# A change to a kernel

A Trainium2 kernel in raw Bass. Each change is traced through the code before it is run; then its result is given, and at the end why.

## The inputs

From the reference program:

~~~python
kernel_name = 'mk_gnn_resnorm_d1_gnn_r8_fc685f'
_drawn_inputs = setup_inputs
def setup_inputs(seed: int=0):
    np.random.seed(seed)
    _w = jnp.asarray
    def _rec_inputs():
        import jax
        import jax.numpy as jnp
        _gk = jax.random.key(seed)
        x = -8.776e-05 + 1 * jax.random.normal(jax.random.fold_in(_gk, 1), (6250, 512), jnp.float32)
        src = jax.random.randint(jax.random.fold_in(_gk, 2), (100000,), 0, 6250, jnp.int32)
        dst = jax.random.randint(jax.random.fold_in(_gk, 3), (100000,), 0, 6250, jnp.int32)
        _o = jnp.argsort(dst, stable=True)
        src = src[_o]
        dst = dst[_o]
        return (x, src, dst)
    x, src, dst = _rec_inputs()
    def _L0_gnn_setup():
        import jax, jax.numpy as jnp
        import numpy as np
        N_NODES = 1250
        N_EDGES = 20000
        D_IN = 512
        D_HID = 1024
        key = jax.random.key(seed)
        ks = jax.random.split(key, 8)
        feat = jax.random.normal(ks[0], (N_NODES, D_IN), dtype=jnp.float32)
        W1 = jax.random.normal(ks[1], (D_IN, D_HID), dtype=jnp.float32) * (1.0 / np.sqrt(D_IN))
        b1 = jnp.zeros((D_HID,), dtype=jnp.float32)
        W2 = jax.random.normal(ks[2], (D_HID, D_IN), dtype=jnp.float32) * (1.0 / np.sqrt(D_HID))
        b2 = jnp.zeros((D_IN,), dtype=jnp.float32)
        eps = jnp.zeros((1,), dtype=jnp.float32)
        src = jax.random.randint(ks[3], (N_EDGES,), 0, N_NODES, dtype=jnp.int32)
        dst = jax.random.randint(ks[4], (N_EDGES,), 0, N_NODES, dtype=jnp.int32)
        return {'feat': feat, 'W1': W1, 'b1': b1, 'W2': W2, 'b2': b2, 'eps': eps, 'src': src, 'dst': dst}
    _L0_gnn_all = _L0_gnn_setup()
    _L0_gnn_in = {k: v for k, v in _L0_gnn_all.items() if k in ('W1', 'b1', 'W2', 'b2', 'eps')}
    del _L0_gnn_all
    return {'x': x, 'src': src, 'dst': dst, 'L0_gnn_W1': _L0_gnn_in['W1'], 'L0_gnn_b1': _L0_gnn_in['b1'], 'L0_gnn_W2': _L0_gnn_in['W2'], 'L0_gnn_b2': _L0_gnn_in['b2'], 'L0_gnn_eps': _L0_gnn_in['eps']}
def setup_inputs(seed=0):
    import zlib
    import numpy as np
    out = dict(_drawn_inputs(seed))
    spreads = {'L0_gnn_b1': (0.0, 0.392), 'L0_gnn_b2': (0.0, 0.27)}
    factors = {}
    for name, (base, spread) in spreads.items():
        noise = np.random.default_rng([zlib.crc32(name.encode()), seed]).standard_normal(out[name].shape)
        drawn = base * np.exp(spread * noise) if base else spread * noise
        out[name] = jnp.asarray(drawn.astype(out[name].dtype))
    for name, factor in factors.items():
        out[name] = (out[name] * factor).astype(out[name].dtype)
    return out
~~~

## The kernel

This version passes the check below. Parts that the changes do not touch are left out, as marked.

~~~python
from contextlib import ExitStack
import concourse.bass as bass
from concourse import mybir
F32 = mybir.dt.float32
F32R = mybir.dt.float32r
I32 = mybir.dt.int32
ALU = mybir.AluOpType
ACT = mybir.ActivationFunctionType
AX = mybir.AxisListType
P = 128
N = 6250
E = 100000
D = 512
HID = 1024
TN = 125
TILES = N // TN
GROUPS = TILES // 2
SLOTS = 17
WIN = SLOTS * P
PAIRED = (SLOTS + 1) // 2
STEPS = 2 * PAIRED
RING = 3
AHEAD = 3
TC = D // P
HC = HID // P
PAIRS = HC // 2
L1_PRODUCTS = HC * TC * 3
L2_PRODUCTS = 2 * HC * 3
ROW = 160
RP = 125
BLK = E // (ROW * RP)
GT = 125
GTILES = E // GT
WPIECES = 8
LN_EPS = 1e-5
FAR = 1.0e6
assert TN * TILES == N and ROW * RP * BLK == E and GT * GTILES == E
AT_WINDOW_F32 = 0
AT_WINDOW_T = 1
AT_TABLES = 5
AT_RST = 2
AT_RST_T = 2
AT_RST_HI = 5
AT_RST_LO = 5
AT_ONEHOT = (3, 4, 6)
FIRST_WINDOW_F32 = (0, 3)
FIRST_WINDOW_T = (0, 4)
FIRST_TABLES = (0, 5)
FIRST_ONEHOT = (1, 1, 1)
ACT_CUT_STEP = (0, 2, 6, 8, 11, 14)
CUT_STEP = (0, 3, 6, 8, 11, 15)
L1_STEP, L1_STEPS = 5, 9
L2_STEP, L2_STEPS = 14, 9
RELU_STEP = (10, 12, 15, 17)
HLO_STEP = (10, 14, 16, 18)
Z_STEP = (7, 9)
B2_STEP = (8, 9)
MOM_STEP = (8, 10)
SQRT_STEP = (10, 12)
RSTD_STEP = (11, 13)
NORM_STEP = (12, 15)
ONEHOT_PIECES = ((0, 6), (6, 12), (12, SLOTS))
def build(nc, x, src, dst, W1, b1, W2, b2, eps, out):
    neigh = nc.dram_tensor("neigh", (N, D), F32, kind="Internal").ap()
    one_src = nc.dram_tensor("one_src", (TILES + AHEAD, WIN), I32, kind="Internal").ap()
    one_dst = nc.dram_tensor("one_dst", (TILES + AHEAD, WIN), I32, kind="Internal").ap()
    with ExitStack() as ctx:
        def sb(name, shape, dt):
            return ctx.enter_context(nc.sbuf_tensor(name, shape, dt))
        def pb(name, shape):
            return ctx.enter_context(nc.psum_tensor(name, shape, F32))
        def sem(name):
            return ctx.enter_context(nc.semaphore(name))
        w1 = [sb(f"w1_{s}", [P, TC, HID], F32R) for s in ("hi", "lo")]
        w2 = [sb(f"w2_{s}", [P, HC, D], F32R) for s in ("hi", "lo")]
        raw = sb("raw", [P, SLOTS, D], F32)
        msg = [sb(f"msg_{s}", [P, RING, 2, D], F32R) for s in ("hi", "lo")]
        onehot = sb("onehot", [P, 2, SLOTS, TN], F32R)
        xt = sb("xt", [P, 4, D], F32)
        rst = sb("rst", [P, 2, D], F32)
        rstT = [sb(f"rstT_{s}", [P, 2, TC, 2 * TN], F32R) for s in ("hi", "lo")]
        late = sb("late", [P, 2, HID], F32)
        hT = [sb(f"hT_{s}", [P, HC, 2 * TN], F32R) for s in ("hi", "lo")]
        z = late[:, 0, :].rearrange("p (f d) -> p f d", f=2)
        hfull = late[:, 1, 0:8 * TN].rearrange("p (a b n) -> p a b n", a=2, b=2)
        b2b = sb("b2b", [P, D], F32)
        b1c = sb("b1c", [P, HC], F32)
        onepe = sb("onepe", [P, 2], F32)
        epsln = sb("epsln", [P, 1], F32)
        ident = sb("ident", [P, P], F32)
        iota_row = sb("iota_row", [P, P], F32)
        iota_col = sb("iota_col", [P, 1], F32)
        first_node = sb("first_node", [P, TILES + AHEAD], F32)
        first_node_col = sb("first_node_col", [P, 1], F32)
        ones = sb("ones", [P, 1], F32)
        win = sb("win", [P, 4, 2, P], I32)
        winf = sb("winf", [P, 2, P], F32)
        idx = sb("idx", [P, 4, SLOTS], I32)
        place = sb("place", [P, 4, SLOTS], F32)
        moments = sb("moments", [P, 2, 6], F32)
        meanvar = sb("meanvar", [P, 2, 2], F32)
        std = sb("std", [P, 2], F32)
        rstd = sb("rstd", [P, 2], F32)
        shift = sb("shift", [P, 2], F32)
        below = sb("below", [P, BLK, TILES], F32)
        lastf = sb("lastf", [P, BLK], F32)
        boundary = sb("boundary", [P, 4], F32)
        rowidx = sb("rowidx", [P, 1], I32)
        rowdst = sb("rowdst", [P, ROW], I32)
        rowcmp = sb("rowcmp", [P, ROW], F32)
        runs = sb("runs", [1, TILES + 1], F32)
        startf = sb("startf", [1, TILES], F32)
        start = sb("start", [1, TILES + AHEAD], I32)
        runlen = sb("runlen", [1, TILES], F32)
        verdict = sb("verdict", [P, 8], F32)
        flag = sb("flag", [1, 1], I32)
        falls_at = 2 * D
        xroom = xt[0:RP, :, :].rearrange("p s d -> p (s d)")
        dsti = xroom[:, 0:BLK * (ROW + 1)].bitcast(I32).rearrange("p (b j) -> p b j", b=BLK)
        falls = xroom[:, falls_at:falls_at + BLK * ROW]
        before = raw[:, :, :].rearrange("p s d -> p (s d)")
        node = before[0:TILES, 4 * D:4 * D + WIN].bitcast(I32)
        zeros = before[:, 9 * D:9 * D + WIN]
        same, copies, earlier, lower = (before[0:GT, 15 * D + i * P:15 * D + i * P + GT] for i in range(4))
        acc = [pb(f"acc{i}", [P, D]) for i in range(2)]
        tables = pb("tables", [P, D])
        turned = pb("turned", [P, TC, P])
        hp = [pb(f"hp{i}", [P, 2, 2 * TN]) for i in range(2)]
        y = [pb(f"y{i}", [P, D]) for i in range(2)]
        s_iota = sem("s_iota")
        s_const = sem("s_const")
        s_small = sem("s_small")
        s_b2 = sem("s_b2")
        s_dst = sem("s_dst")
        s_next = sem("s_next")
        s_prep = sem("s_prep")
        s_prep_pe = sem("s_prep_pe")
        s_rowdst = sem("s_rowdst")
        s_start0 = sem("s_start0")
        s_start = sem("s_start")
        s_flag = sem("s_flag")
        s_wload = [sem(f"s_wload{q}") for q in range(WPIECES)]
        s_whi = sem("s_whi")
        s_wlo = sem("s_wlo")
        s_win = [sem(f"s_win{i}") for i in range(4)]
        s_winf = sem("s_winf")
        s_go = sem("s_go")
        s_winT = sem("s_winT")
        s_idx = sem("s_idx")
        s_place = sem("s_place")
        s_onehot = sem("s_onehot")
        s_gather = [sem(f"s_gather{k}") for k in range(PAIRED)]
        s_mhi = sem("s_mhi")
        s_mlo = sem("s_mlo")
        s_seg = sem("s_seg")
        s_x = [sem(f"s_x{i}") for i in range(4)]
        s_rst = sem("s_rst")
# ... lines 158 to 188 left out
        g_again = sem("g_again")
        block = ctx.enter_context(nc.Block())
        def wait_apart(eng, signal, value):
            value = value if type(value) is int else eng.to_reg(value)
            eng.wait_ge(s_flag, 1)
            eng.wait_ge(signal, value)
        def weights(q):
            if q < TC:
                return [w[:, q, :] for w in w1]
            j = 2 * (q - TC)
            return [w[:, j:j + 2, :].rearrange("p c n -> p (c n)") for w in w2]
        def run_groups(group):
            for g in range(3):
                group(g, 2 * g % 4, 2 * g // 4)
            def pair(it):
                group(2 * it + 1, 2, it)
                group(2 * it + 2, 0, it + 1)
            return pair
        @block.sync
        def _(sp):
            for s, edges in enumerate((src, dst)):
                sp.dma_start(win[0:SLOTS, 0, s, :],
                             edges[0:WIN].rearrange("(k p) -> k p", p=P)).then_inc(s_win[0], 16)
            rows = dst.rearrange("(b q j) -> q b j", b=BLK, q=RP)
            sp.dma_start(dsti[:, :, 0:ROW], rows).then_inc(s_dst, 16)
            sp.dma_start(onepe[:, 0:1], eps.partition_broadcast(P)).then_inc(s_small, 16)
            with nc.allow_non_contiguous_dma(reason="the bias of the hidden layer, one a partition"):
                sp.dma_start(b1c[:, :], b1.rearrange("(c p) -> p c", p=P)).then_inc(s_small, 16)
            nxt = dst.rearrange("(r j) -> r j", j=ROW)
            with nc.allow_non_contiguous_dma(reason="one element of each row of dst"):
                for b in range(BLK):
                    n = RP if b < BLK - 1 else RP - 1
                    sp.dma_start(dsti[0:n, b, ROW:ROW + 1],
                                 nxt[b * RP + 1:b * RP + 1 + n, 0:1]).then_inc(s_next, 16)
                sp.dma_start(dsti[RP - 1:RP, BLK - 1, ROW:ROW + 1],
                             nxt[BLK * RP - 1:BLK * RP, ROW - 1:ROW]).then_inc(s_next, 16)
            def load_weights(q):
                if q < TC:
                    sp.dma_start(late[:, q % 2, :], W1[q * P:(q + 1) * P, :]).then_inc(s_wload[q], 16)
                else:
                    j = 2 * (q - TC)
                    sp.dma_start(late[:, q % 2, :].rearrange("p (c n) -> p c n", c=2),
                                 W2[j * P:(j + 2) * P, :].rearrange("(c p) n -> p c n", p=P)
                                 ).then_inc(s_wload[q], 16)
            for q in range(2):
                load_weights(q)
            sp.wait_ge(s_wlo, 1)
            load_weights(2)
            def in_two(move, tile_rows, room, signal):
                for r0, r1 in ((0, 112), (112, TN)):
                    move(tile_rows, room, r0, r1, signal)
            def load_rows(t, room, r0, r1, signal):
                sp.dma_start(room[r0:r1, :], x[bass.ds(t * TN + r0, r1 - r0), :]).then_inc(signal, 16)
            def store_rows(t, room, r0, r1, signal):
                sp.dma_start(out[bass.ds(t * TN + r0, r1 - r0), :], room[r0:r1, :]).then_inc(signal, 16)
            def load_x(t, slot):
                in_two(load_rows, t, xt[:, slot, :], s_x[slot])
            def main(window_of):
                def load_window(t, slot):
                    s_rows, d_rows = window_of(t)
                    sp.dma_start(win[0:SLOTS, slot, 0, :], s_rows).then_inc(s_win[slot], 16)
                    sp.dma_start(win[0:SLOTS, slot, 1, :], d_rows).then_inc(s_win[slot], 16)
                def load_rest():
                    for q in range(3, WPIECES):
                        sp.wait_ge(s_wlo, q - 1)
                        load_weights(q)
                        if q - 3 < 4:
                            sp.wait_ge(s_seg, q)
                            load_x(q - 3, q - 3)
                    sp.dma_start(b2b[:, :], b2.partition_broadcast(P)).then_inc(s_b2, 16)
                for t in range(1, AHEAD):
                    load_window(t, t)
                def group(g, res, lap):
                    T0 = 2 * g
                    for i in range(2):
                        if not (type(g) is int and g == 0 and i == 0):
                            sp.wait_ge(s_winf, T0 + i)
                        if type(g) is int and g == 0 and i == 1:
                            sp.wait_ge(s_go, 1)
                        load_window(T0 + i + 3, (res + i + 3) % 4)
                    if type(g) is int and g == 0:
                        load_rest()
                    if type(g) is int and g < 2:
                        return
                    for f in range(2):
                        F = T0 - 4 + f
                        sp.wait_ge(s_z1, F + 1)
                        load_x(F + 4, (res + f) % 4)
                        sp.wait_ge(s_norm, F + 1)
                        store(F, f)
                def store(F, f):
                    in_two(store_rows, F, z[:, f, :], s_store[f])
                pair = run_groups(group)
                with sp.Fori(1, GROUPS // 2) as it:
                    pair(it)
                for F in range(TILES - 4, TILES):
                    sp.wait_ge(s_norm, F + 1)
                    store(F, F % 2)
                for f in range(2):
                    sp.wait_ge(s_store[f], 32 * TILES // 2)
                for slot in range(4):
                    n = len(range(slot, TILES + AHEAD, 4))
                    sp.wait_ge(s_win[slot], 32 * n)
            def window_of_edges(t):
                at = sp.value_load(start[0:1, bass.ds(t, 1)], min_val=0, max_val=E - WIN)
                return tuple(a[bass.ds(at, WIN)].rearrange("(k p) -> k p", p=P) for a in (src, dst))
            def window_of_nodes(t):
                return tuple(a[bass.ds(t, 1), :].rearrange("a (k p) -> (a k) p", p=P)
                             for a in (one_src, one_dst))
# ... lines 298 to 314 left out
        def _(pool):
# ... lines 316 to 323 left out
            def gather(table, k, slot, signal):
                pool.indirect_dma_start(
                    out=raw[:, k, :], out_offset=None, in_=table[:, :],
                    in_offset=bass.IndirectOffsetOnAxis(ap=idx[:, slot, k:k + 1], axis=0)).then_inc(signal, 16)
# ... lines 328 to 336 left out
            def main(table):
                def group(g, res, lap):
                    T0 = 2 * g
                    for i in range(2):
                        T = T0 + i
                        if type(T) is int and T == 0:
                            continue
                        wait_apart(pool, s_idx, T + 1)
                        for k in range(SLOTS):
                            if k % 2 == 0:
                                if type(T) is int and T == 1:
                                    pool.wait_ge(s_seg, k // 2 + 1)
                                else:
                                    wait_apart(pool, s_mlo, PAIRED * (T - 2) + k // 2 + 1)
# ... lines 351 to 366 left out
                pool.wait_ge(g_pool, 3)
                pool.dma_start(one_dst[0:TILES, :], node).then_inc(g_table, 16)
                pool.memset(zeros, 0.0).then_inc(g_pool, 1)
                pool.wait_ge(g_pool, 4)
                pool.wait_ge(g_table, 32)
                for t in (one_src, one_dst):
                    pool.dma_start(t[TILES:TILES + AHEAD, :],
                                   zeros[0:AHEAD, :].bitcast(I32)).then_inc(g_zero, 16)
                with pool.Fori(0, TILES) as t:
                    pool.dma_start(neigh[bass.ds(t * TN, TN), :], zeros[0:TN, 0:D]).then_inc(g_zero, 16)
                pool.wait_ge(g_zero, 16 * (TILES + 2))
                pool.memset(before[0:1, 0:1], 0.0).then_inc(g_step, 1)
                with pool.Fori(0, GTILES) as t:
                    wait_apart(pool, g_edge, 32 * t + 32)
                    pool.indirect_dma_start(
                        out=raw[0:GT, 0, :], out_offset=None, in_=x[:, :],
                        in_offset=bass.IndirectOffsetOnAxis(ap=rowidx[0:GT, 0:1], axis=0)).then_inc(g_got, 16)
                    pool.indirect_dma_start(
                        out=raw[0:GT, 1, :], out_offset=None, in_=neigh[:, :],
                        in_offset=bass.IndirectOffsetOnAxis(ap=rowdst[0:GT, 0:1], axis=0)).then_inc(g_got, 16)
                    wait_apart(pool, g_dve, 7 * t + 8)
                    pool.indirect_dma_start(
                        out=neigh[:, :], out_offset=bass.IndirectOffsetOnAxis(ap=rowdst[0:GT, 1:2], axis=0),
                        in_=raw[0:GT, 2, :], in_offset=None, bounds_check=N - 1,
                        oob_is_err=False).then_inc(g_put, 16)
                    wait_apart(pool, g_put, 16 * t + 16)
                    pool.memset(before[0:1, 0:1], 0.0).then_inc(g_step, 1)
                pool.wait_ge(g_step, GTILES + 1)
                pool.wait_ge(g_tab, 2)
                for k in range(SLOTS):
                    gather(neigh, k, 0, g_again)
                main(neigh)
            with pool.Else():
                main(x)
        @block.scalar
        def _(act):
            def cut_weights(q):
                act.wait_ge(s_wload[q], 16)
                act.activation(weights(q)[0], late[:, q % 2, :], ACT.Copy).then_inc(s_whi, 1)
            def rst_hi(T, i, half, m_seen, first):
                act.wait_ge(s_turn, T + 1)
                if not first:
                    act.wait_ge(s_mm1, HC * m_seen)
                act.activation(rstT[0][:, half, :, i * TN:(i + 1) * TN], turned[:, :, 0:TN],
                               ACT.Copy).then_inc(s_rhi, 1)
            def relu_pair(m, jp, first):
                act.wait_ge(s_mm1, HC * m + 2 * jp + 2)
                for jj in range(2):
                    j = 2 * jp + jj
                    if first and j == 0:
                        act.wait_ge(s_wlo, WPIECES)
                    if not (first and jp < 2):
                        act.wait_ge(s_hlo, PAIRS * m + jp - 1)
                    act.activation(hfull[:, jp % 2, jj, :], hp[jp % 2][:, jj, :], ACT.Relu,
                                   bias=b1c[:, j:j + 1]).then_inc(s_relu, 1)
                act.wait_ge(s_relu, HC * m + 2 * jp + 2)
                if not first:
                    act.wait_ge(s_y, 2 * m)
                act.activation(hT[0][:, 2 * jp:2 * jp + 2, :], hfull[:, jp % 2, :, :],
                               ACT.Copy).then_inc(s_hhi, 1)
            def root(F, f):
                act.wait_ge(s_mv, F + 1)
                act.activation(std[0:TN, f:f + 1], meanvar[0:TN, f, 1:2], ACT.Sqrt,
                               bias=epsln[0:TN, 0:1]).then_inc(s_std, 1)
            def normalise(F, f):
                act.wait_ge(s_shift, F + 1)
                act.activation(z[0:TN, f, :], z[0:TN, f, :], ACT.Identity, bias=shift[0:TN, f:f + 1],
                               scale=rstd[0:TN, f:f + 1]).then_inc(s_norm, 1)
            def window_f32(T, slot, lap, first=False):
                act.wait_ge(s_win[slot], 32 * lap + 32)
                if not first:
                    act.wait_ge(s_winT, T)
                act.activation(winf[0:SLOTS, :, :], win[0:SLOTS, slot, :, :], ACT.Copy).then_inc(s_winf, 1)
            def group(g, res, lap):
                T0 = 2 * g
                static = type(g) is int
                half = 0 if res == 0 else 1
                for p in range(STEPS):
                    i, kp = p // PAIRED, p % PAIRED
                    T = T0 + i
                    n = min(2, SLOTS - 2 * kp)
                    if not (static and T == 0):
                        act.wait_ge(s_gather[kp], 16 * n * (T + 1))
                        if not (static and T == 1 and kp < RING):
                            act.wait_ge(s_seg, PAIRED * T + kp + 1 - RING)
                        act.activation(msg[0][:, p % RING, 0:n, :], raw[:, 2 * kp:2 * kp + n, :],
                                       ACT.Copy).then_inc(s_mhi, 1)
                    if static and p + STEPS * g in ACT_CUT_STEP:
                        cut_weights(2 + ACT_CUT_STEP.index(p + STEPS * g))
                    if static and T == 0:
                        for w in range(2):
                            if kp == FIRST_WINDOW_F32[w]:
                                window_f32(1 + w, 1 + w, 0)
                    elif kp == AT_WINDOW_F32:
                        window_f32(T + 2, (res + i + 2) % 4, lap + (res + i + 2) // 4)
                    if kp == AT_RST_HI and not (static and T == 0):
                        if i == 0:
                            rst_hi(T - 1, 1, 1 - half, g - 2, static and g < 3)
                        else:
                            rst_hi(T - 1, 0, half, g - 1, static and g < 2)
                    for jp in range(PAIRS):
                        if p == RELU_STEP[jp] and not (static and g < 1):
                            relu_pair(g - 1, jp, static and g == 1)
                        if p == RELU_STEP[jp] - STEPS and not (static and g < 2):
                            relu_pair(g - 2, jp, static and g == 2)
                    for f in range(2):
                        if p == SQRT_STEP[f] and not (static and g < 2):
                            root(T0 - 4 + f, f)
                        if p == NORM_STEP[f] and not (static and g < 2):
                            normalise(T0 - 4 + f, f)
            window_f32(0, 0, 0, True)
            for q in range(2):
                cut_weights(q)
            act.wait_ge(s_small, 32)
            act.wait_ge(s_const, CONSTS)
            act.wait_ge(s_go, 1)
            pair = run_groups(group)
            with act.Fori(1, GROUPS // 2) as it:
                pair(it)
            last = GROUPS - 1
            for jp in range(PAIRS):
                if RELU_STEP[jp] >= STEPS:
                    relu_pair(last - 1, jp, False)
            rst_hi(TILES - 1, 1, last % 2, last - 1, False)
            for f in range(2):
                root(TILES - 4 + f, f)
                normalise(TILES - 4 + f, f)
            for jp in range(PAIRS):
                relu_pair(last, jp, False)
            for f in range(2):
                root(TILES - 2 + f, f)
                normalise(TILES - 2 + f, f)
        @block.vector
        def _(dve):
            count = [0]
            def link(ins):
                count[0] += 1
                ins.then_inc(s_prep, 1)
                dve.wait_ge(s_prep, count[0])
            dve.memset(ones[:, :], 1.0).then_inc(s_const, 1)
            dve.memset(epsln[:, :], LN_EPS).then_inc(s_const, 1)
            dve.memset(start[:, :], 0).then_inc(s_start0, 1)
            dve.memset(runs[:, :], float(E)).then_inc(s_const, 1)
            dve.memset(verdict[:, :], 0.0).then_inc(s_const, 1)
            dve.wait_ge(s_start0, 1)
            dve.wait_ge(s_iota, 4)
            dve.tensor_scalar(ident[:, :], iota_row[:, :], iota_col[:, 0:1], None,
                              ALU.is_equal).then_inc(s_const, 1)
            def cut_weights(q):
                dve.wait_ge(s_whi, q + 1)
                hi, lo = weights(q)
                dve.tensor_tensor(lo, late[:, q % 2, :], hi.bitcast(F32), ALU.subtract).then_inc(s_wlo, 1)
            def window_tables(T, slot):
                dve.wait_ge(s_winT, T + 1)
                dve.tensor_copy(idx[:, slot, :], tables[:, 0:SLOTS]).then_inc(s_idx, 1)
                dve.tensor_scalar(place[:, slot, :], tables[:, SLOTS:2 * SLOTS],
                                  first_node[:, bass.ds(T, 1)], None, ALU.subtract).then_inc(s_place, 1)
            def one_hots(T, i, slot, piece, first=False, signal=s_onehot):
                dve.wait_ge(s_place, T + 1)
                if not first:
                    dve.wait_ge(s_seg, PAIRED * (T - 1))
                k0, k1 = ONEHOT_PIECES[piece]
                shape = [P, k1 - k0, TN]
                dve.tensor_tensor(onehot[:, i, k0:k1, :],
                                  iota_row[:, 0:TN].unsqueeze(1).to_broadcast(shape),
                                  place[:, slot, k0:k1].unsqueeze(2).to_broadcast(shape),
                                  ALU.is_equal).then_inc(signal, 1)
            window_tables(0, 0)
            dve.wait_ge(s_dst, 16)
            link(dve.tensor_copy(lastf[0:RP, :], dsti[:, :, ROW - 1]))
            shape = [RP, BLK, TILES]
            link(dve.tensor_tensor(below[0:RP, :, :], first_node[0:RP, 0:TILES].unsqueeze(1).to_broadcast(shape),
                                   lastf[0:RP, :].unsqueeze(2).to_broadcast(shape), ALU.is_gt))
            assert count[0] == PREP_BELOW
            one_hots(0, 0, 0, 0, True)
            dve.wait_ge(s_prep_pe, 1)
            link(dve.tensor_scalar(rowidx[0:TILES, :], tables[0:TILES, 0:1], float(BLK * RP - 1), None,
                                   ALU.min))
            assert count[0] == PREP_ROWIDX
            link(dve.tensor_copy(boundary[0:TILES, 0:1], rowidx[0:TILES, :]))
            one_hots(0, 0, 0, 1, True)
            dve.wait_ge(s_next, 16 * (BLK + 1))
            link(dve.tensor_tensor(falls.rearrange("p (b j) -> p b j", b=BLK), dsti[:, :, 0:ROW], dsti[:, :, 1:ROW + 1], ALU.subtract))
            link(dve.tensor_reduce(verdict[0:RP, 0:1], falls, AX.X, ALU.max))
            link(dve.tensor_scalar(verdict[0:RP, 1:2], verdict[0:RP, 0:1], 0.0, None, ALU.is_gt))
            one_hots(0, 0, 0, 2, True)
            dve.wait_ge(s_rowdst, 16)
            link(dve.tensor_scalar(rowcmp[0:TILES, :], rowdst[0:TILES, :], first_node_col[0:TILES, 0:1], None,
                                   ALU.is_lt))
            link(dve.tensor_reduce(boundary[0:TILES, 1:2], rowcmp[0:TILES, :], AX.X, ALU.add))
# ... lines 557 to 561 left out
            assert count[0] == PREP_BOUNDARY
            cut_weights(0)
            dve.wait_ge(s_prep_pe, 2)
            dve.tensor_copy(start[0:1, 0:TILES], tables[0:1, 128:128 + TILES]).then_inc(s_start, 1)
            dve.tensor_copy(startf[:, :], tables[0:1, 128:128 + TILES]).then_inc(s_start, 1)
            dve.tensor_copy(runs[0:1, 0:TILES], tables[0:1, 64:64 + TILES]).then_inc(s_start, 1)
            dve.wait_ge(s_start, 3)
            link(dve.tensor_tensor(runlen[:, :], runs[:, 1:TILES + 1], startf[:, :], ALU.subtract))
            link(dve.tensor_reduce(verdict[0:1, 2:3], runlen[:, :], AX.X, ALU.max))
            link(dve.tensor_scalar(verdict[0:1, 3:4], verdict[0:1, 2:3], float(WIN), tables[0:1, 192:193],
# ... lines 572 to 575 left out
            dve.wait_ge(s_const, CONSTS)
            cut_weights(1)
            dve.wait_ge(s_flag, 1)
            general = dve.value_load(flag[0:1, 0:1], min_val=0, max_val=1)
            with dve.If(general > 0):
# ... lines 581 to 583 left out
                with dve.Fori(0, GTILES) as t:
                    dve.wait_ge(g_edge, 32 * t + 32)
                    dve.wait_ge(g_dve, 7 * t + 1)
                    dve.tensor_copy(boundary[0:GT, 0:1], rowdst[0:GT, 0:1]).then_inc(g_dve, 1)
                    dve.wait_ge(g_dve, 7 * t + 2)
                    dve.tensor_copy(copies, boundary[0:GT, 0:1].to_broadcast([GT, GT])).then_inc(g_dve, 1)
                    dve.wait_ge(g_pe, 2 * t + 1)
                    dve.wait_ge(g_dve, 7 * t + 3)
                    dve.tensor_scalar(same, acc[0][0:GT, 0:GT], boundary[0:GT, 0:1], None,
                                      ALU.is_equal).then_inc(g_dve, 1)
                    dve.wait_ge(g_dve, 7 * t + 4)
                    dve.tensor_tensor(earlier, same, lower, ALU.mult).then_inc(g_dve, 1)
                    dve.wait_ge(g_dve, 7 * t + 5)
                    dve.tensor_reduce(boundary[0:GT, 1:2], earlier, AX.X, ALU.add).then_inc(g_dve, 1)
                    dve.wait_ge(g_dve, 7 * t + 6)
                    dve.scalar_tensor_tensor(out=rowdst[0:GT, 1:2], in0=boundary[0:GT, 1:2], scalar=FAR,
                                             in1=boundary[0:GT, 0:1], op0=ALU.mult,
                                             op1=ALU.add).then_inc(g_dve, 1)
                    dve.wait_ge(g_pe, 2 * t + 2)
                    dve.wait_ge(g_got, 32 * t + 32)
                    dve.wait_ge(g_dve, 7 * t + 7)
                    dve.tensor_tensor(raw[0:GT, 2, :], acc[1][0:GT, :], raw[0:GT, 1, :],
                                      ALU.add).then_inc(g_dve, 1)
                dve.wait_ge(g_win, 32)
                dve.tensor_copy(winf[0:SLOTS, :, :], win[0:SLOTS, 0, :, :]).then_inc(g_winf, 1)
                dve.wait_ge(g_winT, 1)
                dve.tensor_copy(idx[:, 0, :], tables[:, 0:SLOTS]).then_inc(g_tab, 1)
                dve.tensor_scalar(place[:, 0, :], tables[:, SLOTS:2 * SLOTS], first_node[:, 0:1], None,
                                  ALU.subtract).then_inc(g_tab, 1)
                dve.wait_ge(g_tab, 2)
                for piece in range(3):
                    one_hots(0, 0, 0, piece, True, g_onehot)
                dve.wait_ge(g_onehot, 3)
                dve.wait_ge(g_again, 16 * SLOTS)
            dve.memset(startf[0:1, 0:1], 0.0).then_inc(s_go, 1)
            def make_rst(T, i, slot, lap, first):
                dve.wait_ge(s_seg, PAIRED * (T + 1))
                dve.wait_ge(s_x[slot], 32 * lap + 32)
                if not first:
                    dve.wait_ge(s_turn, T - 1)
                dve.scalar_tensor_tensor(out=rst[0:TN, i, :], in0=xt[0:TN, slot, :], scalar=onepe[0:TN, 1:2],
                                         in1=acc[i][0:TN, :], op0=ALU.mult, op1=ALU.add).then_inc(s_rst, 1)
            def rst_lo(T, i, half):
                dve.wait_ge(s_rhi, T + 1)
                cols = slice(i * TN, (i + 1) * TN)
                dve.tensor_tensor(rstT[1][:, half, :, cols], turned[:, :, 0:TN],
                                  rstT[0][:, half, :, cols].bitcast(F32), ALU.subtract).then_inc(s_rlo, 1)
            def h_lo(m, jp):
                dve.wait_ge(s_hhi, PAIRS * m + jp + 1)
                dve.tensor_tensor(hT[1][:, 2 * jp:2 * jp + 2, :], hfull[:, jp % 2, :, :],
                                  hT[0][:, 2 * jp:2 * jp + 2, :].bitcast(F32), ALU.subtract).then_inc(s_hlo, 1)
            def residuals(F, f, slot, stores):
                dve.wait_ge(s_y, F + 1)
                if stores is not None:
                    dve.wait_ge(s_store[f], stores)
                dve.scalar_tensor_tensor(out=z[0:TN, f, :], in0=xt[0:TN, slot, :], scalar=2.0,
                                         in1=y[f][0:TN, :], op0=ALU.mult, op1=ALU.add).then_inc(s_z1, 1)
            def add_b2(F, f):
                dve.wait_ge(s_z1, F + 1)
                if type(F) is int and F == 0:
                    dve.wait_ge(s_b2, 16)
                dve.tensor_tensor(z[0:TN, f, :], z[0:TN, f, :], b2b[0:TN, :], ALU.add).then_inc(s_z2, 1)
            def take_moments(F, f):
                dve.wait_ge(s_z2, F + 1)
                dve.bn_stats(moments[0:TN, f, :], z[0:TN, f, :]).then_inc(s_mom, 1)
                wait_apart(dve, s_mom, F + 1)
                dve.bn_aggr(meanvar[0:TN, f, :], moments[0:TN, f, :]).then_inc(s_mv, 1)
            def scale_shift(F, f):
                dve.wait_ge(s_std, F + 1)
                dve.reciprocal(rstd[0:TN, f:f + 1], std[0:TN, f:f + 1]).then_inc(s_rstd, 1)
                dve.wait_ge(s_rstd, F + 1)
                dve.scalar_tensor_tensor(out=shift[0:TN, f:f + 1], in0=meanvar[0:TN, f, 0:1], scalar=-1.0,
                                         in1=rstd[0:TN, f:f + 1], op0=ALU.mult,
                                         op1=ALU.mult).then_inc(s_shift, 1)
            def group(g, res, lap):
                T0 = 2 * g
                static = type(g) is int
                half = 0 if res == 0 else 1
                for p in range(STEPS):
                    i, kp = p // PAIRED, p % PAIRED
                    T = T0 + i
                    n = min(2, SLOTS - 2 * kp)
                    if not (static and T == 0):
                        dve.wait_ge(s_mhi, PAIRED * (T - 1) + kp + 1)
                        dve.tensor_tensor(msg[1][:, p % RING, 0:n, :], raw[:, 2 * kp:2 * kp + n, :],
                                          msg[0][:, p % RING, 0:n, :].bitcast(F32),
                                          ALU.subtract).then_inc(s_mlo, 1)
                    if static and p + STEPS * g in CUT_STEP:
                        cut_weights(2 + CUT_STEP.index(p + STEPS * g))
                    if static and T == 0:
                        for w in range(2):
                            if kp == FIRST_TABLES[w]:
                                window_tables(1 + w, 1 + w)
                    elif kp == AT_TABLES:
                        window_tables(T + 2, (res + i + 2) % 4)
                    for piece in range(3):
                        if kp == (FIRST_ONEHOT if static and T == 0 else AT_ONEHOT)[piece]:
                            one_hots(T + 1, 1 - i, (res + i + 1) % 4, piece, static and T < 1)
                    if kp == AT_RST and not (static and T == 0):
# ... lines 683 to 685 left out
                    for jp in range(PAIRS):
                        if p == HLO_STEP[jp] and not (static and g < 1):
                            h_lo(g - 1, jp)
                        if p == HLO_STEP[jp] - STEPS and not (static and g < 2):
                            h_lo(g - 2, jp)
                    if static and g < 2:
                        continue
                    for f in range(2):
                        F = T0 - 4 + f
# ... lines 695 to 706 left out
            for jp in range(PAIRS):
                if HLO_STEP[jp] >= STEPS:
                    h_lo(last - 1, jp)
            make_rst(TILES - 1, 1, (TILES - 1) % 4, (TILES - 1) // 4, False)
# ... lines 711 to 720 left out
        def _(pe):
            def window_T(T, first=False):
                if first:
                    pe.wait_ge(s_winf, 1)
                else:
                    wait_apart(pe, s_place, T)
                    wait_apart(pe, s_winf, T + 1)
                for s in range(2):
                    mm = pe.transpose(tables[:, s * SLOTS:(s + 1) * SLOTS], winf[0:SLOTS, s, :],
                                      ident[0:SLOTS, 0:SLOTS])
                mm.then_inc(s_winT, 1)
# ... lines 732 to 762 left out
            def rst_T(T, i, first):
                pe.wait_ge(s_rst, T + 1)
                if not first:
                    pe.wait_ge(s_rlo, T)
                for c in range(TC):
                    mm = pe.transpose(turned[:, c, 0:TN], rst[0:TN, i, c * P:(c + 1) * P],
                                      ident[0:TN, 0:TN])
                mm.then_inc(s_turn, 1)
            def layer1(m, half, first):
                for n in range(L1_PRODUCTS):
                    j, c, term = n // (TC * 3), n // 3 % TC, n % 3
                    jp, jj = j // 2, j % 2
                    if n == 0:
                        pe.wait_ge(s_rlo, 2 * m + 2)
                        if first:
                            pe.wait_ge(s_wlo, TC)
                    if c == 0 and term == 0 and jj == 0 and not (first and jp < 2):
                        pe.wait_ge(s_relu, HC * m + 2 * jp - 2)
# ... lines 781 to 786 left out
            def layer2(m, first, done=0):
                for n in range(done, L2_PRODUCTS):
# ... lines 789 to 793 left out
                    if n == 0 and first:
                        pe.wait_ge(s_wlo, WPIECES)
                    a, b = ((0, 0), (0, 1), (1, 0))[term]
                    mm = pe.matmul(y[f][0:TN, :], hT[a][:, j, f * TN:(f + 1) * TN], w2[b][:, j, :],
# ... lines 798 to 801 left out
            def share(products, steps, q):
                return products * (q + 1) // steps - products * q // steps
            def take(work, n):
                for _ in range(n):
                    next(work, None)
            def group(g, res, lap):
                T0 = 2 * g
                static = type(g) is int
                half = 0 if res == 0 else 1
                one = layer1(g - 1, 1 - half, static and g < 2)
                two = layer2(g - 1, static and g < 2)
                two_before = layer2(g - 2, static and g < 3, L2_PRODUCTS * (STEPS - L2_STEP) // L2_STEPS)
                for p in range(STEPS):
                    i, kp = p // PAIRED, p % PAIRED
                    T = T0 + i
# ... lines 817 to 825 left out
                    for k in range(2 * kp, min(2 * kp + 2, SLOTS)):
# ... lines 827 to 830 left out
                        for s in range(2):
                            mm = pe.matmul(acc[i][0:TN, :], onehot[:, i, k, :], msg[s][:, p % RING, k % 2, :],
                                           start=(k == 0 and s == 0), stop=(k == SLOTS - 1 and s == 1))
                    mm.then_inc(s_seg, 1)
                    if static and T == 0:
                        for w in range(2):
# ... lines 837 to 844 left out
                    if p >= L2_STEP and not (static and g < 1):
                        take(two, share(L2_PRODUCTS, L2_STEPS, p - L2_STEP))
                    if p + STEPS - L2_STEP < L2_STEPS and not (static and g < 2):
                        take(two_before, share(L2_PRODUCTS, L2_STEPS, p + STEPS - L2_STEP))
            pe.wait_ge(s_go, 1)
            pair = run_groups(group)
            with pe.Fori(1, GROUPS // 2) as it:
                pair(it)
            last = GROUPS - 1
            two = layer2(last - 1, False, L2_PRODUCTS * (STEPS - L2_STEP) // L2_STEPS)
            take(two, HC)
            rst_T(TILES - 1, 1, False)
# ... lines 857 to 859 left out
PREP_BELOW = 2
PREP_ROWIDX = PREP_BELOW + 1
PREP_BOUNDARY = PREP_ROWIDX + 8
CONSTS = 6
_INS = ['x', 'src', 'dst', 'L0_gnn_W1', 'L0_gnn_b1', 'L0_gnn_W2', 'L0_gnn_b2', 'L0_gnn_eps']
def kernel(**inputs):
# ... lines 866 to 870 left out
    for name in _INS:
        a = _np.ascontiguousarray(inputs[name])
        arrays[f"in_{name}_dram"] = a
        args.append(nc.dram_tensor(f"in_{name}_dram", a.shape, mybir.dt.from_np(a.dtype), kind="ExternalInput").ap())
    args.append(nc.dram_tensor("out_dram", (N, D), F32, kind="ExternalOutput").ap())
# ... lines 876 to 879 left out
~~~

## The check

Each version is built for the chip and then run in the instruction-level simulator with its race detector on. The run must end, and the outputs must be finite and agree with the reference within bounds. A version can fail by a data race, a semaphore race, a deadlock, NaN or inf, wrong values, a read of memory that it has not written, or a refusal by the build. The simulator fills memory that was never written with NaN and refuses most reads of bytes that still belong to an earlier tile.

## Change 1, to the kernel above

~~~diff
--- before.py
+++ after.py
@@ -45,10 +45,12 @@
 AT_ONEHOT = (3, 4, 6)
 FIRST_WINDOW_F32 = (0, 3)
 FIRST_WINDOW_T = (0, 4)
-FIRST_TABLES = (0, 5)
-FIRST_ONEHOT = (1, 1, 1)
-ACT_CUT_STEP = (0, 2, 6, 8, 11, 14)
-CUT_STEP = (0, 3, 6, 8, 11, 15)
+FIRST_TABLES = (1, 5)
+FIRST_ONEHOT = (2, 2, 2)
+ACT_CUT_STEP = (0, 2, 5, 8, 13)
+CUT_STEP = (0, 1, 3, 6, 8, 14)
+W_BESIDE = (1, 2, 4, 8)
+X_BESIDE = (8, 10, 13, 16)
 L1_STEP, L1_STEPS = 5, 9
 L2_STEP, L2_STEPS = 14, 9
 RELU_STEP = (10, 12, 15, 17)
@@ -114,6 +116,8 @@
         runlen = sb("runlen", [1, TILES], F32)
         verdict = sb("verdict", [P, 8], F32)
         flag = sb("flag", [1, 1], I32)
+        rooms = (late[:, 0, :], late[:, 1, :], rst[:, :, :].rearrange("p i d -> p (i d)"))
+        wstage = [rooms[q % 3] for q in range(WPIECES)]
         falls_at = 2 * D
         xroom = xt[0:RP, :, :].rearrange("p s d -> p (s d)")
         dsti = xroom[:, 0:BLK * (ROW + 1)].bitcast(I32).rearrange("p (b j) -> p b j", b=BLK)
@@ -224,16 +228,16 @@
                              nxt[BLK * RP - 1:BLK * RP, ROW - 1:ROW]).then_inc(s_next, 16)
             def load_weights(q):
                 if q < TC:
-                    sp.dma_start(late[:, q % 2, :], W1[q * P:(q + 1) * P, :]).then_inc(s_wload[q], 16)
+                    sp.dma_start(wstage[q], W1[q * P:(q + 1) * P, :]).then_inc(s_wload[q], 16)
                 else:
                     j = 2 * (q - TC)
-                    sp.dma_start(late[:, q % 2, :].rearrange("p (c n) -> p c n", c=2),
+                    sp.dma_start(wstage[q].rearrange("p (c n) -> p c n", c=2),
                                  W2[j * P:(j + 2) * P, :].rearrange("(c p) n -> p c n", p=P)
                                  ).then_inc(s_wload[q], 16)
-            for q in range(2):
+            for q in range(3):
                 load_weights(q)
             sp.wait_ge(s_wlo, 1)
-            load_weights(2)
+            load_weights(3)
             def in_two(move, tile_rows, room, signal):
                 for r0, r1 in ((0, 112), (112, TN)):
                     move(tile_rows, room, r0, r1, signal)
@@ -249,12 +253,13 @@
                     sp.dma_start(win[0:SLOTS, slot, 0, :], s_rows).then_inc(s_win[slot], 16)
                     sp.dma_start(win[0:SLOTS, slot, 1, :], d_rows).then_inc(s_win[slot], 16)
                 def load_rest():
-                    for q in range(3, WPIECES):
-                        sp.wait_ge(s_wlo, q - 1)
+                    for q in range(4, WPIECES):
+                        sp.wait_ge(s_wlo, q - 2)
+                        sp.wait_ge(s_seg, W_BESIDE[q - 4])
                         load_weights(q)
-                        if q - 3 < 4:
-                            sp.wait_ge(s_seg, q)
-                            load_x(q - 3, q - 3)
+                    for t in range(4):
+                        sp.wait_ge(s_seg, X_BESIDE[t])
+                        load_x(t, t)
                     sp.dma_start(b2b[:, :], b2.partition_broadcast(P)).then_inc(s_b2, 16)
                 for t in range(1, AHEAD):
                     load_window(t, t)
@@ -402,7 +407,7 @@
         def _(act):
             def cut_weights(q):
                 act.wait_ge(s_wload[q], 16)
-                act.activation(weights(q)[0], late[:, q % 2, :], ACT.Copy).then_inc(s_whi, 1)
+                act.activation(weights(q)[0], wstage[q], ACT.Copy).then_inc(s_whi, 1)
             def rst_hi(T, i, half, m_seen, first):
                 act.wait_ge(s_turn, T + 1)
                 if not first:
@@ -452,7 +457,7 @@
                         act.activation(msg[0][:, p % RING, 0:n, :], raw[:, 2 * kp:2 * kp + n, :],
                                        ACT.Copy).then_inc(s_mhi, 1)
                     if static and p + STEPS * g in ACT_CUT_STEP:
-                        cut_weights(2 + ACT_CUT_STEP.index(p + STEPS * g))
+                        cut_weights(3 + ACT_CUT_STEP.index(p + STEPS * g))
                     if static and T == 0:
                         for w in range(2):
                             if kp == FIRST_WINDOW_F32[w]:
@@ -475,7 +480,7 @@
                         if p == NORM_STEP[f] and not (static and g < 2):
                             normalise(T0 - 4 + f, f)
             window_f32(0, 0, 0, True)
-            for q in range(2):
+            for q in range(3):
                 cut_weights(q)
             act.wait_ge(s_small, 32)
             act.wait_ge(s_const, CONSTS)
@@ -515,7 +520,7 @@
             def cut_weights(q):
                 dve.wait_ge(s_whi, q + 1)
                 hi, lo = weights(q)
-                dve.tensor_tensor(lo, late[:, q % 2, :], hi.bitcast(F32), ALU.subtract).then_inc(s_wlo, 1)
+                dve.tensor_tensor(lo, wstage[q], hi.bitcast(F32), ALU.subtract).then_inc(s_wlo, 1)
             def window_tables(T, slot):
                 dve.wait_ge(s_winT, T + 1)
                 dve.tensor_copy(idx[:, slot, :], tables[:, 0:SLOTS]).then_inc(s_idx, 1)
~~~

### Trace

1. Hunks in order.
- Constants: `FIRST_TABLES` (1,5), `FIRST_ONEHOT` (2,2,2), `ACT_CUT_STEP` five entries, `CUT_STEP` (0,1,3,6,8,14), new `W_BESIDE`, `X_BESIDE` (thresholds on `s_seg`).
- `rooms`/`wstage`: three staging rooms, late0, late1, `rst` viewed as [128,1024] fp32. q=0,3,6 use late0; q=1,4,7 late1; q=2,5 `rst`.
- `load_weights`: destination `wstage[q]`; three loads up front, q=3 after `s_wlo>=1`.
- `load_rest`: q=4..7 behind `s_wlo>=q-2` and `s_seg>=W_BESIDE`; the four `load_x` moved behind them with `X_BESIDE`.
- ACT `cut_weights`: reads `wstage[q]`; in-loop index from 3; prologue cuts 0..2.
- DVE `cut_weights`: reads `wstage[q]`.

2. Shapes and counts. `rst` is [128,2,512], so 1024 contiguous fp32 per partition, matching W1 rows (1024) and the W2 view (2×512). No new allocation. ACT cuts q=0,1,2 in the prologue, then q=3..7 at steps 0,2,5,8,13: eight. DVE cuts q=0,1 in the prologue, then `2 + index`: q=2..7 at steps 0,1,3,6,8,14: eight. All steps are below 18, so all fall in g=0. `s_wlo` reaches 8 as `WPIECES` waits require.

3. Room reuse between loads. Load q overwrites the room of q-3. `s_wlo>=q-2` means DVE cuts 0..q-3 are complete, and DVE cut q-3 waited `s_whi>=q-2`, which covers ACT's read. q=3 waits `s_wlo>=1` (cut 0, late0). Each piece has its own `s_wload[q]`. Both readers are covered.

4. `rst` as a room against `make_rst`. Can tile 0's `make_rst` write `rst[0:TN,0,:]` while W2 piece q=5 is still there? It runs at `kp == AT_RST`, T=1, so p=11. DVE cut 5, the last reader, is at p=6. Between them on DVE: cut 6 at p=8 and the `msg[1]` ops at p=9,10,11. An explicit chain also exists: `make_rst` waits `s_x[0]>=32`, and SP issues `load_x(0,0)` only after `s_wlo>=5` (for q=7), which includes cut 5 only if the count is 6. Cut 5 brings `s_wlo` to 6, so that wait stops one short.

5. Another chain for the same pair. DVE p=9 waits `s_mhi>=1`; ACT's p=9 copy follows ACT cut 6 (p=8), which waits `s_wload[6]`, issued after `s_wlo>=4`: cuts 0..3 only. ACT cut 7 (`s_wlo>=5` via SP) is at p=13, too late and still cuts 0..4. So cut 5's read and `make_rst`'s write are ordered through later DVE instructions. The Trainium skill, "PSUM — Partial Sum Buffer", states that the VectorE queue is strict FIFO. `window_tables(2,2)` is at p=5, before cut 5. `make_rst` waits `s_seg>=9` and `s_x[0]`, the latter behind `s_seg>=8`; PE's tile-0 steps depend on prologue work. The `msg[1]` op at p=9 increments `s_mlo`, but nothing printed makes DVE's p=11 wait on a consumer of it: ACT's copy at p=11, which gives `s_mhi>=3`, has no `s_seg` wait of its own (T=1, kp<RING). Order therefore rests on the same in-order engine, read before write, several instructions apart. The Trainium skill, "VectorE: DVE Perf Modes", states that the pipeline flush holds the next op until the pipe is empty, an output hazard; its warning concerns read-after-write, which this is not. The DMA write of q=5 is ordered before cut 5 by `s_wload[5]`→`s_whi>=6`. The read completes before the overwrite on that account.

6. `late` against later users. `relu_pair` first waits `s_wlo>=WPIECES` before writing `hfull` (late1, q=7). `residuals` writes `z` (late0, q=6) after `s_y`, and `layer2` first waits `s_wlo>=8`. Both stand unchanged.

7. Cycle check, SP order in g=0. i=0 window; then `s_winf>=1`, `s_go`, window of tile 4 into slot 0; then `load_rest`.
- q=4: `s_wlo>=2` (prologue), `s_seg>=1`. ACT cut 4 at p=2.
- q=5: `s_wlo>=3` (DVE p=0, needs ACT prologue cut 2), `s_seg>=2`. ACT cut 5 at p=5.
- q=6: `s_wlo>=4` (DVE p=1, ACT p=0), `s_seg>=4`. ACT p=8.
- q=7: `s_wlo>=5` (DVE p=3, ACT p=2), `s_seg>=8`. ACT p=13.
ACT's prologue cut 2 waits only on an unconditional load.

8. Does PE reach `s_seg` 1,2,4,8 without these cuts? PE tile 0 does `window_T` at kp 0 and 4. The first needs `s_place>=1` and `s_winf>=2` (ACT p=0, after cut 3, which needs only `s_wlo>=1`). The second needs `s_place>=2` and `s_winf>=3`. `s_winf` 3 comes at ACT p=3, after cut 4, needing `s_seg>=1`: met. `s_place` 2 comes at DVE p=1, after cut 3 and `s_winT>=2`: met. PE then runs to `s_seg=9`. The message and one-hot waits on PE are left out (lines 817 to 830), as is part of Pool's `main`.

9. DVE order in tile 0. p=1 `window_tables(1,1)`; p=2 three `one_hots(1,...)` waiting `s_place>=2`, now produced at p=1 before them; p=3 cut 4; p=5 `window_tables(2,2)` waits `s_winT>=3` (PE kp=4); p=6 cut 5 needs ACT p=5; p=8 cut 6 needs ACT p=8, `s_seg>=4`. `tables` is rewritten by PE only after `s_place>=2`, the last DVE read of it. All waits are met.

10. x loads. x0 needs `s_seg>=8`; `make_rst(0)` at DVE p=11 uses it. x1 needs `s_seg>=10` (PE p=9), x2 `>=13` (p=12), x3 `>=16` (p=15). Does PE p=12 depend on something behind x1? PE p=11 `rst_T(0)` needs `s_rst>=1`, only x0, issued earlier on SP. ACT p=12 waits `s_seg>=10`; p=13 cut 7 needs load 7, before the x loads; p=15 waits `s_seg>=13`. DVE p=14 cut 7 follows. PE p=15 needs messages of p=15, which need Pool gathers for T=1 (`s_idx>=2`, `s_seg>=k//2+1`). None involves x1..x3, first used at g=1 (T=2, p=2).

11. SP is now held until `s_seg>=16` before g=1. Who needs its windows? ACT p=9 `window_f32(3)` uses slot 3, loaded at i=0. g=1 p=0 uses tile 4, loaded before `load_rest`. Tile 5 (SP g=1, `s_winf>=2`) is needed at ACT step 27, well after `s_seg=16`. No cycle.

12. `xt` aliases `dsti` and `falls`. The x loads previously waited `s_seg>=3..6`; they now wait for 8 or more, a stronger form of the same ordering, and follow `s_go`, which DVE raises after its linked prologue reads. `b2b` is still loaded and waited on with `s_b2`.

13. Semaphores. New waits are monotone thresholds on `s_seg` and `s_wlo`, each incremented by one in-order engine; `s_x[slot]` still totals 32 per lap and is awaited only at the full count.

14. Weighing. Counts, shapes and room rotation agree, and no wait cycle appears in the printed lines. The riskiest new access is `make_rst`'s write to `rst` after cut 5's read of `wstage[5]`; no semaphore count covers it directly, and it is closed by DVE program order, `cut_weights` at step 6 against `kp == AT_RST` at step 11, with ACT's read closed by `dve.wait_ge(s_whi, q + 1)`. If the detector demands a semaphore for that same-engine pair, a data race would be reported. The forecast is a pass, with that race as the remaining risk.

Verdict before the run: it passes the check (chance of passing: 60 in 100).

### Result

The version failed with a data race.

~~~text
RaceCondition: Single-core race (core 0)
WRITE(rst) without proper synchronization with prior op READ(rst) which is DVE instruction #44, but this WRITE is only synchronized with DVE instructions through #41.
Prior Instruction I-3307 : DVE TensorTensor wait:S[s_whi]>=6 out=[dt.float32r@w2_lo_set+1024:[[4096, 128], [1, 1024]]] in=[dt.float32@rst_set:[[1024, 128], [1, 1024]], dt.float32@w2_hi_set+1024:[[4096, 128], [1, 1024]]] op=AluOpType.subtract  update:S[s_wlo]++1
Current Instruction I-3318 : DVE TensorScalarPtr wait:S[s_x0]>=32 out=[dt.float32@rst_set:[[1024, 125], [1, 512]]] in=[dt.float32@xt_set:[[2048, 125], [1, 512]], dt.float32@onepe_set+1:[[2, 125], [1, 1]], dt.float32@acc0_set:[[512, 125], [1, 512]]] op0=AluOpType.mult reverse0=False op1=AluOpType.add reverse1=False apply_transpose=False is_tensor_scalar_addr=False is_scalar_tensor_tensor=True is_tensor_tensor_scan=False negate_second_output=False  update:S[s_rst]++1
~~~

## Trying a fix

Step 14 named this race as the remaining risk: DVE #44, I-3307, reads `rst` in cut 5; I-3318 is `make_rst(0)`, whose `s_x0` chain stops at `s_wlo>=5`. DVE program order does not satisfy the detector, so `make_rst` must wait on the cuts' own count.

~~~diff
--- before.py
+++ after.py
@@ -623,4 +623,6 @@
             dve.memset(startf[0:1, 0:1], 0.0).then_inc(s_go, 1)
             def make_rst(T, i, slot, lap, first):
+                if type(T) is int and T == 0:
+                    dve.wait_ge(s_wlo, WPIECES - 1)
                 dve.wait_ge(s_seg, PAIRED * (T + 1))
                 dve.wait_ge(s_x[slot], 32 * lap + 32)
~~~

Cuts 0 to 6 are issued by step 8, before `make_rst(0)` at step 11, so `s_wlo>=7` covers the reported read and cannot wait on cut 7 at step 14. The wait also covers tile 1's later write to the other half of `rst`. `late` keeps its waits for eight cuts. The left-out call to `make_rst` likely passes a plain integer 0. A second hidden race is the remaining risk. Chance of passing: 87 in 100.

The patched version passed the check.

The run confirms the direct wait, though not on a chip, and bears out the forecast's guess that the left-out call passes a plain integer 0. The patch cures the reported fault with a semaphore count. Its 7 also takes in cut 6, which reads `late`: one cut more than `rst` needs, already ahead of `make_rst(0)` on DVE. The try's "must" is too strong: a wait by SP for `s_wlo>=6` before `load_x(0, 0)` would carry the order to `make_rst(0)` over `s_x[0]` as well, though that was not run. The three rooms, the new steps and the later x loads all stay.

## Why change 1 failed

The deciding rule fits the message: a DVE write needs a semaphore chain or an explicit drain after an earlier DVE read of the same bytes, even though both are on the same engine. In the printed lines of the original kernel DVE never reads `rst`; PE is its reader, and `dve.wait_ge(s_turn, T - 1)` covers that.

Likely only the checker objects (not run on a chip). Four DVE instructions lie between the pair. The Trainium skill, "VectorE: DVE Perf Modes", reports that one intervening op removed a measured same-engine read-after-write hazard; the pair here is a write after a read.

The trace in hindsight. Steps 4 and 5 found the exact pair and counted correctly. Step 5 then closed it with "its warning concerns read-after-write, which this is not". That rests on the absence of a rule, and it assumes that the detector accepts queue order on one engine. The cited page also says that the flush is a start-to-start gap and not a data-visibility fence, and that an op which is not held starts earlier; the step left both out.

The printed code gave a hint: `link`, `dve.wait_ge(s_rstd, F + 1)` and `wait_apart(dve, s_mom, F + 1)` all make DVE wait on itself. The last two guard a read after a write, so they show that queue order alone is not relied on there, but they do not settle write-after-read.

With no quoted wait on the path covering cut 5, step 14 should have forecast the race that it listed as "the remaining risk". The deciding counts of steps 2 and 4 hold, and the patched version's pass shows no second fault that this check finds behind this one.

To carry over. When a change borrows a buffer as a staging room, find the semaphore wait that orders its owner's first write after the last staging read. If the best chain stops short of that read and only same-engine program order remains, expect this detector to report a race.
